# A change to a kernel

A Trainium2 kernel in raw Bass. Each change is traced through the code before it is run; then its result is given, and at the end why.

## The inputs

From the reference program:

~~~python
kernel_name = 'mk_adj_seq_d2_adj_r2_b2ab8b'
~~~

The reference program's inputs, by name, type and shape:

~~~text
x: float32 [16, 512, 256]
adj: float32 [16, 512, 512]
L0_gnn_Wq: float32 [256, 256]
L0_gnn_bq: float32 [256]
L0_gnn_Wk: float32 [256, 256]
L0_gnn_bk: float32 [256]
L0_gnn_Wc: float32 [256, 256]
L0_gnn_gamma: float32 [256]
L0_gnn_beta: float32 [256]
L1_gnn_Wq: float32 [256, 256]
L1_gnn_bq: float32 [256]
L1_gnn_Wk: float32 [256, 256]
L1_gnn_bk: float32 [256]
L1_gnn_Wv: float32 [256, 256]
L1_gnn_bv: float32 [256]
L1_gnn_Wo: float32 [256, 256]
L1_gnn_bo: float32 [256]
L1_gnn_gamma: float32 [256]
L1_gnn_beta: float32 [256]
~~~

## The kernel

This version passes the check below. Parts that the changes do not touch are left out, as marked.

~~~python
from contextlib import ExitStack
import concourse.bass as bass
from concourse import mybir
F32 = mybir.dt.float32
F32R = mybir.dt.float32r
BF16 = mybir.dt.bfloat16
ALU = mybir.AluOpType
ACT = mybir.ActivationFunctionType
AX = mybir.AxisListType
P = 128
HEADS = 8
QUADS_PER_GRAPH = 8
PER_GROUP = 4
GROUPS = HEADS // PER_GROUP
MASKED = -1e18
MAX_FLOOR = -1e17
ADJ_MIN = 1e-8
WEIGHT_BUFFERS = 3
LN_EPS = 1e-5
TINY = 1e-30
DMA = 16
class Phase:
    def __init__(self, t, i, j):
        self.t, self.i, self.j = t, i, j
# ... lines 25 to 39 stand in the diff
    ("max1", 1, 1), ("q0", 0), ("q0", 1), ("scores1", 0, 0), ("bias",), ("u", 0), ("reciprocal", 1, 2),
    ("scores1", 0, 1), ("u", 1), ("scores1", 1, 0), ("reciprocal", 1, 3), ("u", 2), ("max0", 0),
    ("normalise", 1), ("scores1", 1, 1), ("max0", 1), ("u", 3), ("high_output", 1), ("max0", 2),
    ("scores1", 2, 0), ("low_output", 1), ("max0", 3), ("max1", 1, 2), ("max1", 1, 3), ("scores1", 2, 1),
    ("floor",), ("project",), ("skip_back",), ("max1", 1, 4), ("max1", 1, 5), ("shift0",), ("max1", 1, 6),
    ("stats1",), ("max1", 1, 7), ("values1", 0), ("values1", 1), ("max1", 1, 8), ("max1", 1, 9),
    ("denominators1", 0), ("scores0", 0), ("scores0", 1), ("skip_back",), ("output",), ("scores0", 2),
    ("scores1", 3, 0), ("scores0", 3), ("norm1",), ("max1", 1, 10), ("residual",), ("max1", 1, 11),
    ("max1", 1, 12), ("denominators1", 1), ("denominators1", 2), ("max1", 1, 13), ("max1", 1, 14),
    ("max1", 1, 15), ("context0", 0), ("scores1", 3, 1), ("mrow1", 1), ("context0", 1), ("context0", 2),
    ("scores1", 4, 0), ("values1", 2), ("scores1", 4, 1), ("mask", 4, 0), ("context0", 3),
    ("scores1", 5, 0), ("denominators1", 3), ("sums_w", 0), ("stats0",), ("norm0",), ("reciprocal", 0, 0),
    ("values1", 3), ("denominators1", 4), ("reciprocal", 0, 1), ("scores1", 5, 1), ("sums_v", 0),
    ("transpose", 0), ("mask", 5, 0), ("scores1", 6, 0), ("values1", 4), ("transpose", 1),
    ("scores1", 6, 1), ("skip_front",), ("values1", 5), ("reciprocal", 0, 2), ("reciprocal", 0, 3),
    ("q1", 0), ("k1", 0), ("normalise", 0), ("scores1", 7, 0), ("denominators1", 5), ("max1", 0, 0),
    ("max1", 0, 1), ("max1", 0, 2), ("scores1", 7, 1), ("q1", 1), ("high_output", 0), ("max1", 0, 3),
    ("max1", 0, 4), ("max1", 0, 5), ("denominators1", 6), ("clip",), ("values1", 6), ("max1", 0, 6),
    ("max1", 0, 7), ("k1", 1), ("max1", 0, 8), ("denominators1", 7), ("max1", 0, 9), ("max1", 0, 10),
    ("values1", 7), ("max1", 0, 11), ("max1", 0, 12), ("max1", 0, 13), ("v", 0), ("max1", 0, 14),
# ... lines 60 to 82 stand in the diff
    n = sum(1 for q, _ in dve_masks(ph.kind) if q <= quad)
    return n if by_dve else 2 * quad + 2 - n
def masks_before(ph, by_dve):
    n = len(dve_masks("steady"))
    return ph.i * (n if by_dve else 2 * QUADS_PER_GRAPH - n)
MISC_BANKS = 4
MISC_DRAIN = {
    "q0": "dve", "u": "act", "max0": "dve", "scores0": "act",
    "context0": "dve", "transpose": "dve", "q1": "dve", "k1": "dve", "v": "act", "max1": "dve",
    "mrow1": "dve",
    "skip_back": None, "skip_front": None,
# ... lines 94 to 100 stand in the diff
def is_tail(stage):
    return stage[0] in TAIL or stage[:2] in (("reciprocal", GROUPS - 1), ("normalise", GROUPS - 1), ("high_output", GROUPS - 1), ("low_output", GROUPS - 1))
def stages(ph):
    def present(stage):
        if stage[0] == "prepare":
            return True
        return ph.tail if is_tail(stage) else ph.back if is_back(stage) else ph.front
    return [s for s in ORDERS[ph.kind] if present(s)]
class MiscBanks:
    def __init__(self, graphs):
        self.uses = {ph.kind: [s for s in stages(ph) if s[0] in MISC_DRAIN]
                     for ph in (Phase(None, None, 0), Phase(0, 1, 2), Phase(0, 1, None))}
        assert all(len(self.uses[k]) % MISC_BANKS == 0 for k in ("first", "steady"))
        assert all(MISC_DRAIN[s[0]] for k in ("first", "steady") for s in self.uses[k][-MISC_BANKS:])
        self.graphs = graphs
    @staticmethod
    def _number(uses, what):
        return sum(1 for s in uses if MISC_DRAIN[s[0]] and what in ("fill", MISC_DRAIN[s[0]]))
    def _base(self, ph, what):
        first, steady = (self._number(self.uses[k], what) for k in ("first", "steady"))
        if ph.kind == "first":
            return 0
        return (ph.i if ph.kind == "steady" else self.graphs - 1) * steady + first
    def bank(self, ph, *stage):
# ... lines 125 to 144 left out
        use = self.uses[self._kind_before(ph)][n]
# ... lines 146 to 149 left out
def two_layer_graph_attention(nc, x, x_t, adj_t, wq0, wk0, wc0, wq1_t, wk1_t, wv1_t, wo1_t,
                              channel_cols, channel_rows, out):
    B, N, D = x.shape
    T = N // P
    C = D // P
    DK = D // HEADS
# ... lines 156 to 166 left out
    with ExitStack() as ctx:
# ... lines 168 to 171 left out
        def sem(name):
            return ctx.enter_context(nc.semaphore(name))
# ... lines 174 to 177 left out
        minus_half = sb("minus_half", [P, T])
        eps = sb("eps", [P, T])
        scratch = sb("scratch", [P, 1])
        split_weights = [tuple(sb(n + part, [P, C, width], F32R) for part in ("_high", "_low"))
                         for n, width in (("A0", D), ("Wc0", D + 2), ("Wq1", D), ("Wk1", D), ("Wv1", D), ("Wo1", D))]
        A0, Wc0, Wq1, Wk1, Wv1, Wo1 = split_weights
# ... lines 184 to 188 left out
        spread = sb("spread", [P, 4, D])
        S_G0, S_RES, S_G1, S_B1 = range(4)
# ... lines 191 to 193 left out
        ABSENT = sb("ABSENT", [P, T, N], BF16)
        absent = sb("absent", [P, 1])
        Q0H, Q0L = (sb(n, [P, C, N], F32R) for n in ("Q0H", "Q0L"))
        U = sb("U", [P, T, 1 + D + 2])
# ... lines 198 to 219 left out
        PR = [sb(f"PR{n}", [P, PER_GROUP, N]) for n in range(WEIGHT_BUFFERS)]
        sums_v = sb("sums_v", [P, N])
        sums_w = sb("sums_w", [P, N])
# ... lines 223 to 227 left out
        OTH, OTL = (sb(n, [P, C, N], F32R) for n in ("OTH", "OTL"))
        res = sb("res", [P, T, D])
        z = sb("z", [P, T, D])
        st1 = sb("st1", [P, T, 6])
        mv1 = sb("mv1", [P, T, 2])
        ve1 = sb("ve1", [P, T])
        rstd1 = sb("rstd1", [P, T])
        WQT, WKT, BQ_WIDE = res[:, 0:C, :], res[:, C:2 * C, :], xn[:, 0:C, 0:P]
        MISC = [ps(f"misc{n}", [P, N]) for n in range(MISC_BANKS)]
        ST = [ps(f"scores{n}", [P, N]) for n in range(2)]
        PV = ps("values", [P, N])
        DEN = ps("denominators", [P, N])
# ... lines 240 to 283 left out
        stack_loaded = [sem(f"stack_loaded{g}") for g in range(GROUPS)]
        mrow_loaded = [sem(f"mrow_loaded{g}") for g in range(GROUPS)]
# ... lines 286 to 290 left out
        denominators_summed = sem("denominators_summed")
        values_out = sem("values_out")
        denominators_out = sem("denominators_out")
        normalised = sem("normalised")
        output_high = sem("output_high")
        output_low = sem("output_low")
        proj_filled = sem("proj_filled")
        z_added = sem("z_added")
        stats1_ready = sem("stats1_ready")
        rstd1_ready = sem("rstd1_ready")
        zn_ready = sem("zn_ready")
# ... lines 302 to 307 stand in the diff
        def misc_bank(ph, *stage):
            return MISC[misc.bank(ph, *stage)]
        def wait_drained(eng, ph, *stage):
            e = MISC_DRAIN[stage[0]]
            eng.wait_ge(misc_drained[e], misc.count(ph, e, *stage))
        def wait_filled(eng, ph, *stage):
            eng.wait_ge(misc_filled, misc.count(ph, "fill", *stage))
        def graph_of(ph, g):
            return ph.t if g == GROUPS - 1 else ph.i
# ... lines 317 to 322 stand in the diff
            with eng.Fori(1, B - 1) as i:
                step(Phase(i - 1, i, i + 1))
            step(Phase(B - 2, B - 1, None))
            step(Phase(B - 1, None, None))
        def follow(ph, do):
            for stage, *where in stages(ph):
                if stage in do:
                    do[stage](ph, *where)
        @block.sync
        def _(sp):
            def load_stacks(g, heads=range(PER_GROUP)):
                for h in heads:
                    part = slice(DK * h, DK * (h + 1))
                    for stack, parts in ((QS, (Q1H, Q1H, Q1L)), (KS, (K1H, K1L, K1H))):
                        for row, src in zip((HI_HI, HI_LO, LO_HI), parts):
                            sp.dma_start(stack[row:row + DK, PER_GROUP * g + h, :].bitcast(F32),
                                         src[part, g, :].bitcast(F32)).then_inc(stack_loaded[g], DMA)
            def load_mrow(g):
                row = QS[MROW:STACK, PER_GROUP * g:PER_GROUP * (g + 1), :].bitcast(F32)
                sp.dma_start(row.rearrange("o h (t q) -> o (h t) q", q=P),
                             nm1[g][:].bitcast(F32)).then_inc(mrow_loaded[g], DMA)
            def load_xt(j):
                sp.dma_start(XT, x_t[j].rearrange("(c p) n -> p c n", p=P)).then_inc(xt_loaded, DMA)
            def load_x(j):
                sp.dma_start(X[:], x[j].rearrange("(t p) e -> p t e", p=P)).then_inc(x_loaded, DMA)
            def load_adj(j):
                sp.dma_start(ADJ[:], adj_t[j].rearrange("(t p) q -> p t q", p=P)).then_inc(adj_loaded, DMA)
            def load_second_mrow(ph):
                wait_drained(sp, ph, "mrow1", 1)
                load_mrow(1)
            def store(i):
                sp.wait_ge(out_ready, i + 1)
                sp.dma_start(out[i].rearrange("(t p) e -> p t e", p=P), z[:]).then_inc(out_stored, DMA)
            def finish_front(ph):
                i, j = ph.i, ph.j
                sp.wait_ge(misc_drained["dve"], misc.count_before(ph, "k1", 0))
# ... lines 359 to 361 left out
                if ph.front:
                    sp.wait_ge(adj_clipped, i + 1)
                    load_adj(j)
                load_stacks(0, range(PER_GROUP // 2, PER_GROUP))
                sp.wait_ge(misc_drained["dve"], misc.count_before(ph, "mrow1", 0))
# ... lines 367 to 370 left out
            for w, src in zip(raw_weights[:2], (wq0, wk0)):
                sp.dma_start(w, src.rearrange("(c p) e -> p c e", p=P)).then_inc(folded_loaded, DMA)
            sp.dma_start(cols[:], channel_cols).then_inc(first_loaded, DMA)
            load_xt(0)
            sp.dma_start(raw_weights[RAW_C0], wc0.rearrange("(c p) e -> p c e", p=P)).then_inc(first_loaded, DMA)
            load_adj(0)
            for w, src in zip(raw_weights[3:], (wq1_t, wk1_t, wv1_t, wo1_t)):
                sp.dma_start(w, src.rearrange("(c p) e -> p c e", p=P)).then_inc(rest_loaded, DMA)
            sp.dma_start(rows, channel_rows).then_inc(rest_loaded, DMA)
            load_x(0)
            first = Phase(None, 0, 1)
            finish_front(first)
            load_second_mrow(first)
            with sp.Fori(1, B - 1) as i:
                ph = Phase(i - 1, i, i + 1)
                finish_front(ph)
                store(i - 1)
                load_second_mrow(ph)
            last = Phase(B - 2, B - 1, None)
# ... lines 390 to 397 stand in the diff
                before = misc.before(ph, *stage)
                if before is not None:
                    pe.wait_ge(misc_drained[before[0]], before[1])
                return misc_bank(ph, *stage)
            pe.wait_ge(ident_ready, 1)
            pe.wait_ge(folded_loaded, FOLDED_LOADS * DMA)
            for bank, raw in ((MISC[0], raw_weights[RAW_Q0]), (MISC[1], raw_weights[RAW_K0])):
                for e in range(C):
                    for c in range(C):
                        turn = pe.transpose(bank[:, D * e + P * c:D * e + P * (c + 1)],
                                            raw[:, c, P * e:P * (e + 1)], ident[:])
# ... lines 409 to 411 left out
            for c in range(C):
                for e in range(C):
                    fold = pe.matmul(MISC[2][:, D * c:D * (c + 1)], WQT[:, e, P * c:P * (c + 1)], WKT[:, e, :],
                                     start=(e == 0), stop=(e == C - 1))
            fold.then_inc(weights_folded, 1)
            pe.wait_ge(first_loaded, FIRST_LOADS * DMA)
# ... lines 418 to 425 left out
            for e in range(C):
                mm = pe.matmul(MISC[3][:, 2 * C:2 * C + 1], BQ_WIDE[:, e, :], cols[:, BK0, e:e + 1],
                               start=(e == 0), stop=(e == C - 1))
            mm.then_inc(biases_folded, 1)
            def prepare(ph, part):
                if part == 0:
                    pe.wait_ge(rest_loaded, REST_LOADS * DMA)
                    for n, w in enumerate(raw_weights[m] for m in SCALED):
                        for c in range(C):
                            for k in range(C):
                                mm = pe.matmul(ST[0][:, C * n + c:C * n + c + 1],
                                               w[:, k, P * c:P * (c + 1)], cols[:, B0, k:k + 1],
                                               start=(k == 0), stop=(k == C - 1))
                    mm.then_inc(bias_columns_filled, 1)
# ... lines 440 to 453 left out
            def products(weights, src):
                return [(w, s, k) for w, s in ((weights[0], src[0]), (weights[1], src[0]), (weights[0], src[1]))
                        for k in range(C)]
            def project(ph, stage, c, weights, src, wait_for=None):
                wait_for_weights(ph, weights, c == 0)
                bank = fill(ph, stage, c)
                terms = products(weights, src)
                for n, (w, s, k) in enumerate(terms):
                    if wait_for:
                        wait_for(s, k)
                    mm = pe.matmul(bank[:], w[:, k, P * c:P * (c + 1)], s[:, k, :],
                                   start=(n == 0), stop=(n == len(terms) - 1))
                mm.then_inc(misc_filled, 1)
            def context_rows(ph, t):
                wait_for_weights(ph, Wc0, t == 0)
                bank = fill(ph, "u", t)
                terms = products(Wc0, X_PARTS)
                for n, (w, s, k) in enumerate(terms):
                    mm = pe.matmul(bank[:, 0:D + 2], s[:, k, P * t:P * (t + 1)], w[:, k, :],
                                   start=(n == 0), stop=(n == len(terms) - 1))
                mm.then_inc(misc_filled, 1)
            def project_rows(ph, stage, m, weights, src):
                wait_for_weights(ph, weights, m == 0)
                bank = fill(ph, stage, m)
                terms = products(weights, src)
                for half in range(2):
                    t = 2 * m + half
                    for n, (w, s, k) in enumerate(terms):
                        mm = pe.matmul(bank[:, D * half:D * (half + 1)], s[:, k, P * t:P * (t + 1)],
                                       w[:, k, :], start=(n == 0), stop=(n == len(terms) - 1))
                mm.then_inc(misc_filled, 1)
            X_PARTS, XN_PARTS = (XTH, XTL), (XNH, XNL)
            def wait_for_weights(ph, weights, first):
                if ph.kind == "first" and first:
                    pe.wait_ge(weight_low, split_weights.index(weights) + 1)
            def q0(ph, c):
                def wait_for_x(part, k):
                    pe.wait_ge(xt_high if part is XTH else xt_low, ph.j * C + k + 1)
                project(ph, "q0", c, A0, X_PARTS, wait_for_x if c == 0 else None)
            def q1(ph, c):
# ... lines 494 to 496 left out
            def max0(ph, t):
                if t == 0:
                    wait_drained(pe, ph, "q0", 1)
                    pe.wait_ge(bias_built, ph.j + 1)
                bank = fill(ph, "max0", t)
# ... lines 502 to 504 left out
                for k in range(T):
                    mm = pe.matmul(bank[:, P * k:P * (k + 1)], ABSENT[:, k, q], masked_bf[:],
                                   start=False, stop=(k == T - 1))
                mm.then_inc(misc_filled, 1)
            def scores0(ph, k):
                bank = fill(ph, "scores0", k)
# ... lines 511 to 519 left out
                pe.matmul(bank[:], masked_bf[:], ABSENT[:, k, :], start=False, stop=True).then_inc(misc_filled, 1)
            def context0(ph, t):
                if t == 0:
                    wait_drained(pe, ph, "scores0", T - 1)
                bank = fill(ph, "context0", t)
                for k in range(T):
                    mm = pe.matmul(bank[:, 0:D + 1], P0[:, k, P * t:P * (t + 1)], U[:, k, 0:D + 1],
                                   start=(k == 0), stop=(k == T - 1))
                mm.then_inc(misc_filled, 1)
            def transpose(ph, c):
                bank = fill(ph, "transpose", c)
                for t in range(T):
                    if c == 0:
                        pe.wait_ge(xn_ready, ph.j * T + t + 1)
                    mm = pe.transpose(bank[:, P * t:P * (t + 1)], xn[:, t, P * c:P * (c + 1)], ident[:])
                mm.then_inc(misc_filled, 1)
            def max1(ph, g, n):
                if n == 0 and g == 0:
                    wait_drained(pe, ph, "k1", 0)
                elif n == 0:
                    pe.wait_ge(misc_drained["dve"], misc.count_before(ph, "k1", 1))
                bank = fill(ph, "max1", g, n)
                t, h = divmod(n, PER_GROUP)
                part = slice(DK * h, DK * (h + 1))
                pe.matmul(bank[:], Q1H[part, g, P * t:P * (t + 1)], K1H[part, g, :],
                          start=True, stop=True).then_inc(misc_filled, 1)
            def mrow1(ph, g):
                wait_drained(pe, ph, "max1", g, PER_GROUP * T - 1)
                pe.matmul(fill(ph, "mrow1", g)[0:MAXIMA, 0:P], mx1[:, g, :, :].rearrange("p h t -> p (h t)"),
                          ident[:], start=True, stop=True).then_inc(misc_filled, 1)
            def scores1(ph, quad, pair):
                g, k = divmod(quad, T)
                if k == 0 and pair == 0:
                    pe.wait_ge(stack_loaded[g], (ph.i + 1) * (STACK_DMAS * DMA))
                    pe.wait_ge(mrow_loaded[g], (ph.i + 1) * DMA)
# ... lines 555 to 561 left out
            def sums1(ph, quad, bank, first):
                g, k = divmod(quad, T)
                if quad == 0 and ph.tail:
                    pe.wait_ge(z_added, ph.t * 2 + (1 if bank is PV else 2))
# ... lines 566 to 572 left out
                if quad > 0 and k == 0:
                    pe.wait_ge(values_out if bank is PV else denominators_out, ph.i * GROUPS + g)
                for h in range(PER_GROUP):
                    c = DK * (PER_GROUP * g + h)
                    w = V[:, k, c:c + DK] if bank is PV else ones[:, 0:DK]
                    mm = pe.matmul(bank[DK * h:DK * (h + 1), :], w, PR[quad % WEIGHT_BUFFERS][:, h, :],
                                   start=(k == 0), stop=(k == T - 1))
                return mm
            def values_first(ph, quad):
                order = ORDERS[ph.kind]
                return order.index(("values1", quad)) < order.index(("denominators1", quad))
            def values1(ph, quad):
                sums1(ph, quad, PV, values_first(ph, quad)).then_inc(values_summed, 1)
            def denominators1(ph, quad):
                sums1(ph, quad, DEN, not values_first(ph, quad)).then_inc(denominators_summed, 1)
            def project_out(ph):
                terms = products(Wo1, (OTH, OTL))
                pe.wait_ge(output_high, ph.t * GROUPS + GROUPS)
                for t in range(T):
                    bank = (PV, DEN)[t // 2]
                    for n, (w, s, k) in enumerate(terms):
                        if t == 0 and s is OTL:
                            pe.wait_ge(output_low, ph.t * GROUPS + k + 1)
                        mm = pe.matmul(bank[:, D * (t % 2):D * (t % 2 + 1)], s[:, k, P * t:P * (t + 1)],
# ... lines 597 to 604 stand in the diff
                "v": lambda ph, n: project_rows(ph, "v", n, Wv1, XN_PARTS),
                "max1": max1, "mrow1": mrow1, "scores1": scores1, "values1": values1,
                "denominators1": denominators1, "project": project_out,
            }
            run(pe, lambda ph: follow(ph, do))
        @block.scalar
        def _(act):
            def weight_high_part(raw):
                act.copy(split_weights[raw - 1][0][:], raw_weights[raw]).then_inc(weight_high, 1)
            def prepare(ph, part):
                if part == 3:
                    folded_high()
                elif part == 1:
# ... lines 618 to 622 left out
                    for n, bank in enumerate(SPREAD_BANKS):
                        act.copy(spread[:, n, :], bank).then_inc(spread_ready, 1)
            act.wait_ge(weights_turned, 2)
            act.copy(WKT, MISC[1][:].rearrange("p (e i) -> p e i", e=C)).then_inc(turned_out["act"], 1)
            def folded_high():
                act.wait_ge(weights_folded, 1)
                act.copy(A0[0][:], MISC[2][:].rearrange("p (c e) -> p c e", c=C)).then_inc(weight_high, 1)
                act.wait_ge(biases_folded, 1)
                act.copy(Wc0[0][:, :, D:D + 1], MISC[3][:, 0:C].unsqueeze(2))
                act.copy(Wc0[0][:, :, 0:D], raw_weights[RAW_C0]).then_inc(weight_high, 1)
            def split(ph, c):
                if c == 0:
                    act.wait_ge(xt_loaded, ph.j * DMA + DMA)
                act.copy(XTH[:, c, :], XT[:, c, :]).then_inc(xt_high, 1)
            def hi(ph, stage, c, dst, bias):
# ... lines 638 to 640 left out
                act.activation(dst[:, c, :], misc_bank(ph, stage, c)[:], ACT.Identity,
                               bias=cols[:, bias, c:c + 1]).then_inc(hi_written, 1)
# ... lines 643 to 647 left out
            def context_rows(ph, t):
                wait_filled(act, ph, "u", t)
                act.copy(U[:, t, 1:1 + D + 2], misc_bank(ph, "u", t)[:, 0:D + 2]).then_inc(misc_drained["act"], 1)
            def floor(ph):
                wait_drained(act, ph, "u", T - 1)
                act.activation(bounds0[:, :, FLOOR], U[:, :, 1 + D], ACT.Identity,
                               bias=floor_bias[:, 0:1]).then_inc(floor0_ready, 1)
            def shift0(ph):
# ... lines 656 to 658 left out
            def exp0(ph, k):
                wait_filled(act, ph, "scores0", k)
                act.activation(P0[:, k, :], misc_bank(ph, "scores0", k)[:], ACT.Exp,
                               scale=SCALE0).then_inc(misc_drained["act"], 1)
            def exp1(ph, quad, pair):
                if quad >= WEIGHT_BUFFERS and pair == 0:
                    act.wait_ge(values_summed, ph.i * QUADS + quad - WEIGHT_BUFFERS + 1)
                    act.wait_ge(denominators_summed, ph.i * QUADS + quad - WEIGHT_BUFFERS + 1)
                for n in range(2):
                    h = 2 * pair + n
                    act.wait_ge(scores_filled, ph.i * TILES + PER_GROUP * quad + h + 1)
                    act.activation(PR[quad % WEIGHT_BUFFERS][:, h, :], ST[n][:], ACT.Exp,
                                   scale=SCALE1).then_inc(exp_done, 1)
            def copy_values(ph, g):
                act.wait_ge(values_summed, ph.i * QUADS + (g + 1) * T)
                if g > 0 or ph.tail:
                    act.wait_ge(output_low, ph.i * GROUPS + g)
                act.copy(sums_v[:], PV[:]).then_inc(values_out, 1)
            def copy_denominators(ph, g):
                act.wait_ge(denominators_summed, ph.i * QUADS + (g + 1) * T)
                if g > 0 or ph.tail:
                    act.wait_ge(normalised, ph.i * GROUPS + g)
                act.copy(sums_w[:], DEN[:]).then_inc(denominators_out, 1)
# ... lines 682 to 687 stand in the diff
            do = {
                "prepare": prepare, "split": split,
                "q0": lambda ph, c: hi(ph, "q0", c, Q0H, BQ0),
                "u": context_rows, "floor": floor, "shift0": shift0,
                "scores0": exp0, "transpose": xn_high,
                "q1": lambda ph, c: hi(ph, "q1", c, Q1H, BQ1),
# ... lines 694 to 700 stand in the diff
        def _(dve):
            FRONT_STEPS = 2 * T
            BACK_STEPS = GROUPS * T
            dve.memset(ones[:], 1.0).then_inc(consts_set, 1)
            dve.memset(ones_r[:].bitcast(F32), 1.0).then_inc(consts_set, 1)
            for part in Wc0:
                dve.memset(part[:, :, D + 1:D + 2].bitcast(F32), 0.0).then_inc(consts_set, 1)
            dve.memset(minus_half[:], -0.5).then_inc(consts_set, 1)
            dve.memset(eps[:], LN_EPS).then_inc(consts_set, 1)
            dve.memset(U[:, :, 0:1], 1.0).then_inc(consts_set, 1)
            dve.memset(bv_wide, 0.0).then_inc(consts_set, 1)
            dve.wait_ge(ident_ready, 1)
            dve.tensor_scalar(masked_bf[:], ident[:], MASKED, None, ALU.mult).then_inc(ident_ready, 1)
            dve.wait_ge(weights_turned, 1)
            dve.tensor_copy(WQT, MISC[0][:].rearrange("p (e i) -> p e i", e=C)).then_inc(turned_out["dve"], 1)
            dve.wait_ge(first_loaded, FIRST_LOADS * DMA)
            dve.wait_ge(consts_set, CONSTS)
            for e in range(C):
                dve.tensor_scalar(BQ_WIDE[:, e, :], ones[:], cols[:, BQ0, e:e + 1], None, ALU.mult).then_inc(bias_widened, 1)
            def weight_low_part(raw):
                high, low = split_weights[raw - 1]
                dve.wait_ge(weight_high, raw)
                dve.tensor_tensor(low[:], raw_weights[raw], high[:].bitcast(F32), ALU.subtract)\
                   .then_inc(weight_low, 1)
            def folded_low():
                dve.wait_ge(weight_high, 1)
                dve.tensor_tensor(A0[1][:], MISC[2][:].rearrange("p (c e) -> p c e", c=C), A0[0][:].bitcast(F32),
                                  ALU.subtract).then_inc(weight_low, 1)
                dve.wait_ge(weight_high, 2)
                dve.tensor_copy(cols[:, BQ0, :], MISC[3][:, C:2 * C]).then_inc(query_bias_ready, 1)
# ... lines 731 to 733 left out
                dve.tensor_tensor(Wc0[1][:, :, 0:D], raw_weights[RAW_C0], Wc0[0][:, :, 0:D].bitcast(F32),
                                  ALU.subtract).then_inc(weight_low, 1)
            def prepare(ph, part):
                if part == 3:
                    folded_low()
                elif part == 0:
# ... lines 740 to 744 left out
                    for c in range(C):
                        dve.tensor_scalar(bv_wide[:, c, :], bv_wide[:, c, :], cols[:, BV1, c:c + 1], None,
                                          ALU.add).then_inc(bv_widened, 1)
                    for n in SCALED:
                        raw = raw_weights[n]
                        for c in range(C):
                            dve.tensor_scalar(raw[:, c, :], raw[:, c, :], cols[:, G0, c:c + 1], None,
                                              ALU.mult).then_inc(weight_scaled, 1)
# ... lines 753 to 755 left out
            def split(ph, c):
                dve.wait_ge(xt_high, ph.j * C + c + 1)
                dve.tensor_tensor(XTL[:, c, :], XT[:, c, :], XTH[:, c, :].bitcast(F32),
                                   ALU.subtract).then_inc(xt_low, 1)
# ... lines 760 to 762 left out
            def xn_low(ph, c):
                wait_high(ph, "transpose", c)
                dve.tensor_tensor(XNL[:, c, :], misc_bank(ph, "transpose", c)[:],
                                  XNH[:, c, :].bitcast(F32), ALU.subtract).then_inc(misc_drained["dve"], 1)
            def lo(ph, stage, c, dst, hi_part, bias):
                wait_high(ph, stage, c)
                dve.scalar_tensor_tensor(out=dst[:, c, :], in0=misc_bank(ph, stage, c)[:],
                                         scalar=cols[:, bias, c:c + 1], in1=hi_part[:, c, :].bitcast(F32),
                                         op0=ALU.add, op1=ALU.subtract).then_inc(misc_drained["dve"], 1)
            def clip(ph):
# ... lines 773 to 775 left out
            def bias(ph):
                dve.wait_ge(adj_loaded, ph.j * DMA + DMA)
                dve.tensor_scalar(ABSENT[:], ADJ[:], 0.0, None, ALU.is_equal, ALU.add,
                                  accum_out=absent[:]).then_inc(bias_built, 1)
            def mask(ph, quad, pair):
                dve.wait_ge(adj_clipped, ph.i + 1)
                dve.wait_ge(exp_done, ph.i * TILES + PER_GROUP * quad + 2 * pair + 2)
                w, clipped = mask_operands(quad, pair)
                dve.tensor_tensor(w, w, clipped, ALU.mult).then_inc(masked_dve, 1)
            def max0(ph, t):
                wait_filled(dve, ph, "max0", t)
                dve.tensor_reduce(bounds0[:, t, MAXIMUM:MAXIMUM + 1], misc_bank(ph, "max0", t)[:], AX.X,
                                  ALU.max, negate=True).then_inc(misc_drained["dve"], 1)
            def shift0(ph):
                wait_drained(dve, ph, "max0", T - 1)
                dve.wait_ge(floor0_ready, ph.j + 1)
                dve.tensor_reduce(nm0[:], bounds0[:], AX.X, ALU.min).then_inc(nm0_ready, 1)
            def max1(ph, g, n):
                t, h = divmod(n, PER_GROUP)
                wait_filled(dve, ph, "max1", g, n)
                dve.tensor_reduce(mx1[:, g, h, t:t + 1], misc_bank(ph, "max1", g, n)[:], AX.X,
                                  ALU.max, negate=True).then_inc(misc_drained["dve"], 1)
            def mrow1(ph, g):
                wait_filled(dve, ph, "mrow1", g)
                dve.tensor_copy(nm1[g][:], misc_bank(ph, "mrow1", g)[0:MAXIMA, 0:P])\
                   .then_inc(misc_drained["dve"], 1)
            def context0(ph, t):
                base = ph.j * FRONT_STEPS
                bank = misc_bank(ph, "context0", t)
                wait_filled(dve, ph, "context0", t)
                if t == 0:
                    dve.wait_ge(x_loaded, ph.j * DMA + DMA)
                dve.tensor_scalar(den0[:, t:t + 1], bank[:, 0:1], TINY, None, ALU.max).then_inc(front_step, 1)
                dve.wait_ge(front_step, base + 2 * t + 1)
                dve.reciprocal(rden0[:, t:t + 1], den0[:, t:t + 1]).then_inc(front_step, 1)
# ... lines 811 to 814 left out
                wait_drained(dve, ph, "context0", t)
                dve.bn_stats(st0[:, t, :], X[:, t, :]).then_inc(stats_step, 1)
            def stats0(ph):
                dve.wait_ge(stats_step, ph.j * T + T)
                dve.memset(scratch[:], 0.0)
                for t in range(T):
                    dve.bn_aggr(mv0[:, t, :], st0[:, t, :]).then_inc(stats0_ready, 1)
            def norm0(ph):
                dve.wait_ge(rstd0_ready, ph.j + 1)
                if ph.back:
                    dve.wait_ge(res_ready, ph.i + 1)
                for t in range(T):
                    dve.tensor_scalar(xn[:, t, :], X[:, t, :], mv0[:, t, 0:1], rstd0[:, t:t + 1],
                                      ALU.subtract, ALU.mult).then_inc(xn_ready, 1)
            def reciprocal(ph, g, part):
                if part == 0:
                    dve.wait_ge(denominators_out, graph_of(ph, g) * GROUPS + g + 1)
                q = slice(P * part, P * (part + 1))
                dve.reciprocal(sums_w[:, q], sums_w[:, q]).then_inc(back_step, 1)
            def normalise(ph, g):
                dve.wait_ge(back_step, graph_of(ph, g) * BACK_STEPS + (g + 1) * T)
                dve.wait_ge(values_out, graph_of(ph, g) * GROUPS + g + 1)
                dve.tensor_tensor(sums_v[:], sums_v[:], sums_w[:], ALU.mult).then_inc(normalised, 1)
            def low_output(ph, g):
                dve.wait_ge(output_high, graph_of(ph, g) * GROUPS + g + 1)
                dve.tensor_tensor(OTL[:, g, :], sums_v[:], OTH[:, g, :].bitcast(F32),
                                  ALU.subtract).then_inc(output_low, 1)
            def add_residual(ph):
                dve.wait_ge(res_ready, ph.t + 1)
                dve.wait_ge(out_stored, ph.t * DMA + 1)
                for n, bank in enumerate((PV, DEN)):
                    dve.wait_ge(proj_filled, ph.t * 2 + n + 1)
                    dve.tensor_tensor(z[:, 2 * n:2 * n + 2, :], bank[:].rearrange("p (t e) -> p t e", t=2),
                                      res[:, 2 * n:2 * n + 2, :], ALU.add).then_inc(z_added, 1)
            def stats1(ph):
                dve.wait_ge(z_added, ph.t * 2 + 2)
                for t in range(T):
                    dve.bn_stats(st1[:, t, :], z[:, t, :]).then_inc(tail_step, 1)
                dve.wait_ge(tail_step, ph.t * T + T)
                dve.memset(scratch[:], 0.0)
                for t in range(T):
                    dve.bn_aggr(mv1[:, t, :], st1[:, t, :]).then_inc(stats1_ready, 1)
            def norm1(ph):
                dve.wait_ge(rstd1_ready, ph.t + 1)
# ... lines 859 to 865 stand in the diff
                "stats0": stats0, "norm0": norm0, "stats1": stats1,
                "transpose": xn_low,
                "q1": lambda ph, c: lo(ph, "q1", c, Q1L, Q1H, BQ1),
                "k1": lambda ph, c: lo(ph, "k1", c, K1L, K1H, BK1),
                "max1": max1, "mrow1": mrow1, "reciprocal": reciprocal, "normalise": normalise, "low_output": low_output,
                "project": add_residual,
                "norm1": norm1,
            }
            run(dve, lambda ph: follow(ph, do))
        @block.gpsimd
        def _(pool):
            POOL_STEPS0 = 1
            POOL_STEPS1 = 2
            pool.memset(z[:, 0, 0:1], 0.0).then_inc(out_stored, 1)
# ... lines 880 to 886 left out
            def prepare(ph, part):
# ... lines 888 to 891 left out
            def residual(ph):
                pool.wait_ge(xn_ready, ph.i * T + T)
                pool.tensor_tensor(res[:], xn[:], all_rows(S_G0), ALU.mult).then_inc(res_step, 1)
                pool.wait_ge(res_step, ph.i + 1)
                pool.tensor_tensor(res[:], res[:], all_rows(S_RES), ALU.add).then_inc(res_ready, 1)
            def rstd(var, ve, dst, step_sem, before, done):
                pool.tensor_tensor(ve[:], var, eps[:], ALU.add).then_inc(step_sem, 1)
                pool.wait_ge(step_sem, before + 1)
                pool.tensor_tensor(dst[:], ve[:], minus_half[:], ALU.pow).then_inc(done, 1)
            def mask(ph, quad, pair):
                if (quad, pair) in dve_masks(ph.kind):
                    return
                if quad == 0 and pair == 0:
                    pool.wait_ge(adj_clipped, ph.i + 1)
                pool.wait_ge(exp_done, ph.i * TILES + PER_GROUP * quad + 2 * pair + 2)
                w, clipped = mask_operands(quad, pair)
                pool.tensor_tensor(w, w, clipped, ALU.mult).then_inc(masked_pool, 1)
            def rstd0_of(ph):
                pool.wait_ge(stats0_ready, ph.j * T + T)
                rstd(mv0[:, :, 1], ve0, rstd0, pool_step0, ph.j * POOL_STEPS0, rstd0_ready)
                pool.wait_ge(xn_ready, ph.j * T + T)
            def rstd1_of(ph):
                pool.wait_ge(stats1_ready, ph.t * T + T)
                rstd(mv1[:, :, 1], ve1, rstd1, pool_step1, ph.t * POOL_STEPS1, rstd1_ready)
                pool.wait_ge(zn_ready, ph.t * T + T)
            def output(ph):
                pool.wait_ge(zn_ready, ph.t * T + T)
# ... lines 919 to 925 stand in the diff
    import numpy as np
    import concourse.bacc as bacc
    from concourse.bass_utils import run_bass_kernel_spmd
    nc = bacc.Bacc("TRN2", target_bir_lowering=False, num_devices=1)
    arrays, args = {}, []
    def give(name, a):
        a = np.ascontiguousarray(a)
        arrays[name] = a
        args.append(nc.dram_tensor(name, a.shape, mybir.dt.from_np(a.dtype), kind="ExternalInput").ap())
    x, adj = np.asarray(inputs["x"]), np.asarray(inputs["adj"])
    give("x", x)
# ... lines 937 to 949 left out
~~~

## The check

Each version is built for the chip and then run in the instruction-level simulator with its race detector on. The run must end, and the outputs must be finite and agree with the reference within bounds. A version can fail by a data race, a semaphore race, a deadlock, NaN or inf, wrong values, a read of memory that it has not written, or a refusal by the build. The simulator fills memory that was never written with NaN and refuses most reads of bytes that still belong to an earlier tile. The race detector takes semaphore waits and drains, with what follows from them, as order. Queue order serves between TensorE's matmuls and transposes, except in the row-tile case below; on another engine it does not order a compute instruction's write after an earlier compute instruction's read, whatever the distance. It also counts as data races, when nothing orders them, two engines on one PSUM bank and 32-partition quadrant, reads included; two matmuls from different row tiles of one tiling mode into one bank and quadrant; and two Pool instructions in which different Q7 cores both read or both write the same 16 partitions, the cores being counted from each operand's start partition. A wait on an engine's compute instruction covers its earlier compute instructions. Most reads of SBUF or PSUM bytes last written under another tensor's name are refused, padding included.

## Change 1, to the kernel above

~~~diff
--- before.py
+++ after.py
@@ -25,15 +25,14 @@
         self.tail, self.back, self.front = (n is not None for n in (t, i, j))
         self.kind = ("steady" if self.front else "last") if self.back else ("first" if self.front else "end")
 FIRST = [
-    ("split", 0), ("split", 1), ("prepare", 3), ("bias",), ("q0", 0), ("q0", 1), ("u", 0), ("u", 1), ("u", 2), ("max0", 0),
-    ("skip_front",), ("max0", 1), ("max0", 2), ("max0", 3), ("u", 3), ("floor",), ("shift0",),
-    ("scores0", 0), ("scores0", 1), ("prepare", 0), ("scores0", 2), ("scores0", 3), ("prepare", 1),
-    ("context0", 0), ("context0", 1), ("context0", 2), ("context0", 3), ("stats0",), ("norm0",),
-    ("transpose", 0), ("transpose", 1), ("prepare", 2), ("q1", 0), ("k1", 0), ("max1", 0, 0),
-    ("max1", 0, 1), ("max1", 0, 2), ("max1", 0, 3), ("q1", 1), ("max1", 0, 4), ("v", 0), ("max1", 0, 5),
-    ("clip",), ("max1", 0, 6), ("max1", 0, 7), ("max1", 0, 8), ("max1", 0, 9), ("max1", 0, 10),
-    ("max1", 0, 11), ("max1", 0, 12), ("k1", 1), ("max1", 0, 13), ("max1", 0, 14), ("max1", 0, 15),
-    ("v", 1), ("mrow1", 0),
+    ("split", 0), ("split", 1), ("prepare", 3), ("q0", 0), ("bias",), ("q0", 1), ("u", 0), ("clip",), ("u", 1), ("u", 2),
+    ("max0", 0), ("max0", 1), ("u", 3), ("max0", 2), ("floor",), ("max0", 3), ("shift0",), ("scores0", 0),
+    ("scores0", 1), ("prepare", 0), ("scores0", 2), ("scores0", 3), ("prepare", 1), ("context0", 0),
+    ("context0", 1), ("context0", 2), ("context0", 3), ("stats0",), ("norm0",), ("transpose", 0),
+    ("transpose", 1), ("q1", 0), ("k1", 0), ("max1", 0, 0), ("skip_front",), ("max1", 0, 1), ("max1", 0, 2),
+    ("max1", 0, 3), ("max1", 0, 4), ("max1", 0, 5), ("max1", 0, 6), ("q1", 1), ("max1", 0, 7),
+    ("prepare", 2), ("max1", 0, 8), ("max1", 0, 9), ("max1", 0, 10), ("max1", 0, 11), ("max1", 0, 12),
+    ("max1", 0, 13), ("v", 0), ("v", 1), ("max1", 0, 14), ("max1", 0, 15), ("k1", 1), ("mrow1", 0),
 ]
 SCHEDULE = [
     ("reciprocal", 1, 0), ("skip_back",), ("split", 0), ("split", 1), ("max1", 1, 0), ("reciprocal", 1, 1),
@@ -60,23 +59,27 @@
     ("sums_w", 1), ("max1", 0, 15), ("low_output", 0), ("v", 1), ("mrow1", 0), ("sums_v", 1),
 ]
 LAST = [
-    ("max1", 1, 0), ("reciprocal", 1, 0), ("reciprocal", 1, 1), ("reciprocal", 1, 2), ("scores1", 0, 0),
-    ("scores1", 0, 1), ("high_output", 1), ("reciprocal", 1, 3), ("max1", 1, 1), ("max1", 1, 2),
-    ("normalise", 1), ("mask", 0, 1), ("max1", 1, 3), ("scores1", 1, 0), ("max1", 1, 4), ("max1", 1, 5),
-    ("scores1", 1, 1), ("scores1", 2, 0), ("low_output", 1), ("max1", 1, 6), ("max1", 1, 7), ("max1", 1, 8),
-    ("max1", 1, 9), ("scores1", 2, 1), ("project",), ("scores1", 3, 0), ("stats1",), ("denominators1", 0),
-    ("max1", 1, 10), ("denominators1", 1), ("norm1",), ("values1", 0), ("max1", 1, 11), ("max1", 1, 12),
-    ("denominators1", 2), ("max1", 1, 13), ("output",), ("max1", 1, 14), ("scores1", 3, 1), ("values1", 1),
-    ("values1", 2), ("max1", 1, 15), ("mask", 3, 0), ("residual",), ("mrow1", 1), ("scores1", 4, 0),
-    ("scores1", 4, 1), ("scores1", 5, 0), ("mask", 3, 1), ("values1", 3), ("scores1", 5, 1), ("mask", 4, 0),
-    ("mask", 4, 1), ("mask", 5, 0), ("denominators1", 3), ("sums_v", 0), ("sums_w", 0), ("scores1", 6, 0),
-    ("reciprocal", 0, 0), ("values1", 4), ("reciprocal", 0, 1), ("denominators1", 4), ("scores1", 6, 1),
-    ("values1", 5), ("scores1", 7, 0), ("mask", 6, 0), ("denominators1", 5), ("reciprocal", 0, 2),
-    ("scores1", 7, 1), ("values1", 6), ("reciprocal", 0, 3), ("mask", 7, 0), ("denominators1", 6),
-    ("high_output", 0), ("denominators1", 7), ("mask", 7, 1), ("values1", 7), ("normalise", 0),
-    ("sums_v", 1), ("sums_w", 1), ("low_output", 0),
+    ("reciprocal", 1, 0), ("max1", 1, 0), ("reciprocal", 1, 1), ("max1", 1, 1), ("max1", 1, 2),
+    ("scores1", 0, 0), ("reciprocal", 1, 2), ("reciprocal", 1, 3), ("normalise", 1), ("scores1", 0, 1),
+    ("scores1", 1, 0), ("max1", 1, 3), ("max1", 1, 4), ("low_output", 1), ("max1", 1, 5), ("max1", 1, 6),
+    ("high_output", 1), ("scores1", 1, 1), ("project",), ("mask", 2, 0), ("scores1", 2, 0),
+    ("scores1", 2, 1), ("denominators1", 0), ("stats1",), ("values1", 0), ("max1", 1, 7),
+    ("denominators1", 1), ("max1", 1, 8), ("norm1",), ("scores1", 3, 0), ("max1", 1, 9), ("output",),
+    ("scores1", 3, 1), ("values1", 1), ("max1", 1, 10), ("max1", 1, 11), ("max1", 1, 12), ("max1", 1, 13),
+    ("max1", 1, 14), ("values1", 2), ("max1", 1, 15), ("denominators1", 2), ("mrow1", 1), ("mask", 3, 0),
+    ("scores1", 4, 0), ("scores1", 4, 1), ("mask", 3, 1), ("residual",), ("scores1", 5, 0), ("mask", 4, 0),
+    ("scores1", 5, 1), ("values1", 3), ("denominators1", 3), ("mask", 4, 1), ("sums_w", 0), ("mask", 5, 0),
+    ("scores1", 6, 0), ("sums_v", 0), ("denominators1", 4), ("reciprocal", 0, 0), ("mask", 6, 0),
+    ("reciprocal", 0, 1), ("scores1", 6, 1), ("values1", 4), ("denominators1", 5), ("reciprocal", 0, 2),
+    ("scores1", 7, 0), ("reciprocal", 0, 3), ("scores1", 7, 1), ("normalise", 0), ("mask", 7, 0),
+    ("denominators1", 6), ("mask", 7, 1), ("high_output", 0), ("denominators1", 7), ("low_output", 0),
+    ("values1", 5), ("values1", 6), ("sums_w", 1), ("values1", 7), ("sums_v", 1),
 ]
-ORDERS = {"first": FIRST, "steady": SCHEDULE, "last": LAST, "end": SCHEDULE}
+END = [
+    ("part", 0), ("part", 1), ("low", 0), ("part", 2), ("low", 1), ("part", 3), ("low", 2), ("sum", 0),
+    ("low", 3), ("sum", 1), ("sum", 2), ("sum", 3), ("finish", 0), ("finish", 1),
+]
+ORDERS = {"first": FIRST, "steady": SCHEDULE, "last": LAST, "end": END}
 def dve_masks(kind):
     return [s[1:] for s in ORDERS[kind] if s[0] == "mask"]
 def masks(ph, by_dve, quad):
@@ -94,7 +97,7 @@
 }
 BACK = ("residual", "mask", "scores1", "values1", "denominators1", "sums_v", "sums_w",
         "reciprocal", "normalise", "high_output", "low_output", "skip_back")
-TAIL = ("project", "stats1", "norm1", "output")
+TAIL = ("project", "stats1", "norm1", "output", "part", "low", "sum", "finish")
 SPLIT = ("q0", "transpose", "q1", "k1")
 def is_back(stage):
     return stage[0] in BACK or stage[:2] in (("max1", 1), ("mrow1", 1))
@@ -302,6 +305,19 @@
         res_ready = sem("res_ready")
         out_ready = sem("out_ready")
         out_stored = sem("out_stored")
+        part_inverted = sem("part_inverted")
+        part_normalised = sem("part_normalised")
+        part_high = sem("part_high")
+        part_low = sem("part_low")
+        tile_projected = sem("tile_projected")
+        tile_added = sem("tile_added")
+        tile_stats_step = sem("tile_stats_step")
+        tile_stats_ready = sem("tile_stats_ready")
+        pair_variance = sem("pair_variance")
+        pair_rstd = sem("pair_rstd")
+        tile_normed = sem("tile_normed")
+        pair_scaled = {"pool": sem("pair_scaled_pool"), "dve": sem("pair_scaled_dve")}
+        pair_ready = {"pool": sem("pair_ready_pool"), "dve": sem("pair_ready_dve")}
         FOLDED_LOADS, FIRST_LOADS, REST_LOADS = 2, 1 + 1, 4 + 1
         CONSTS = 9
         block = ctx.enter_context(nc.Block())
@@ -317,6 +333,8 @@
         def mask_operands(quad, pair):
             w = PR[quad % WEIGHT_BUFFERS][:, 2 * pair:2 * pair + 2, :]
             return w, CLIP[:, quad % T, :].unsqueeze(1).broadcast_to([P, 2, N])
+        def pair_rows(n):
+            return spread[:, n, :].unsqueeze(1).broadcast_to([P, 2, D])
         def run(eng, step):
             step(Phase(None, None, 0))
             step(Phase(None, 0, 1))
@@ -390,8 +408,11 @@
             finish_front(last)
             store(B - 2)
             load_second_mrow(last)
-            store(B - 1)
-            sp.wait_ge(out_stored, B * DMA + 1)
+            for half, e in enumerate(("pool", "dve")):
+                sp.wait_ge(pair_ready[e], 1)
+                ts = slice(2 * half, 2 * half + 2)
+                sp.dma_start(out[B - 1].rearrange("(t p) e -> p t e", p=P)[:, ts, :], z[:, ts, :]).then_inc(out_stored, DMA)
+            sp.wait_ge(out_stored, (B + 1) * DMA + 1)
         @block.tensor
         def _(pe):
             def fill(ph, *stage):
@@ -597,8 +618,18 @@
                                        w[:, k, :], start=(n == 0), stop=(n == len(terms) - 1))
                     if t % 2:
                         mm.then_inc(proj_filled, 1)
+            def project_tile(ph, t):
+                if t == 0:
+                    pe.wait_ge(output_low, ph.t * GROUPS + GROUPS - 1)
+                pe.wait_ge(part_low, t + 1)
+                bank = (PV, DEN)[t // 2]
+                terms = products(Wo1, (OTH, OTL))
+                for n, (w, s, k) in enumerate(terms):
+                    mm = pe.matmul(bank[:, D * (t % 2):D * (t % 2 + 1)], s[:, k, P * t:P * (t + 1)],
+                                   w[:, k, :], start=(n == 0), stop=(n == len(terms) - 1))
+                mm.then_inc(tile_projected, 1)
             do = {
-                "prepare": prepare, "q0": q0,
+                "prepare": prepare, "q0": q0, "low": project_tile,
                 "u": context_rows, "max0": max0, "scores0": scores0, "context0": context0,
                 "transpose": transpose, "q1": q1,
                 "k1": lambda ph, c: project(ph, "k1", c, Wk1, XN_PARTS),
@@ -682,6 +713,10 @@
             def high_output(ph, g):
                 act.wait_ge(normalised, graph_of(ph, g) * GROUPS + g + 1)
                 act.copy(OTH[:, g, :], sums_v[:]).then_inc(output_high, 1)
+            def part_high_output(ph, t):
+                act.wait_ge(part_normalised, t + 1)
+                q = slice(P * t, P * (t + 1))
+                act.copy(OTH[:, GROUPS - 1, q], sums_v[:, q]).then_inc(part_high, 1)
             def xn_high(ph, c):
                 wait_filled(act, ph, "transpose", c)
                 act.copy(XNH[:, c, :], misc_bank(ph, "transpose", c)[:]).then_inc(hi_written, 1)
@@ -694,7 +729,7 @@
                 "k1": lambda ph, c: hi(ph, "k1", c, K1H, BK1),
                 "v": lambda ph, n: rows_out(ph, "v", n, V),
                 "scores1": exp1, "sums_v": copy_values, "sums_w": copy_denominators,
-                "high_output": high_output,
+                "high_output": high_output, "part": part_high_output,
             }
             run(act, lambda ph: follow(ph, do))
         @block.vector
@@ -859,7 +894,46 @@
                 for t in range(T):
                     dve.tensor_scalar(z[:, t, :], z[:, t, :], mv1[:, t, 0:1], rstd1[:, t:t + 1],
                                       ALU.subtract, ALU.mult).then_inc(zn_ready, 1)
+            def invert_and_normalise(ph, t):
+                if t == 0:
+                    dve.wait_ge(denominators_out, ph.t * GROUPS + GROUPS)
+                q = slice(P * t, P * (t + 1))
+                dve.reciprocal(sums_w[:, q], sums_w[:, q]).then_inc(part_inverted, 1)
+                if t == 0:
+                    dve.wait_ge(values_out, ph.t * GROUPS + GROUPS)
+                dve.wait_ge(part_inverted, t + 1)
+                dve.tensor_tensor(sums_v[:, q], sums_v[:, q], sums_w[:, q], ALU.mult).then_inc(part_normalised, 1)
+            def part_low_output(ph, t):
+                dve.wait_ge(part_high, t + 1)
+                q = slice(P * t, P * (t + 1))
+                dve.tensor_tensor(OTL[:, GROUPS - 1, q], sums_v[:, q], OTH[:, GROUPS - 1, q].bitcast(F32),
+                                  ALU.subtract).then_inc(part_low, 1)
+            def add_and_measure(ph, t):
+                if t == 0:
+                    dve.wait_ge(res_ready, ph.t + 1)
+                    dve.wait_ge(out_stored, ph.t * DMA + 1)
+                dve.wait_ge(tile_projected, t + 1)
+                bank = (PV, DEN)[t // 2]
+                dve.tensor_tensor(z[:, t, :], bank[:, D * (t % 2):D * (t % 2 + 1)], res[:, t, :],
+                                  ALU.add).then_inc(tile_added, 1)
+                dve.wait_ge(tile_added, t + 1)
+                dve.bn_stats(st1[:, t, :], z[:, t, :]).then_inc(tile_stats_step, 1)
+                dve.wait_ge(tile_stats_step, t + 1)
+                dve.memset(scratch[:], 0.0)
+                dve.bn_aggr(mv1[:, t, :], st1[:, t, :]).then_inc(tile_stats_ready, 1)
+            def finish(ph, half):
+                dve.wait_ge(pair_rstd, half + 1)
+                for t in range(2 * half, 2 * half + 2):
+                    dve.tensor_scalar(z[:, t, :], z[:, t, :], mv1[:, t, 0:1], rstd1[:, t:t + 1],
+                                      ALU.subtract, ALU.mult).then_inc(tile_normed, 1)
+                if half == 1:
+                    dve.wait_ge(tile_normed, T)
+                    pair = z[:, 2:4, :]
+                    dve.tensor_tensor(pair, pair, pair_rows(S_G1), ALU.mult).then_inc(pair_scaled["dve"], 1)
+                    dve.wait_ge(pair_scaled["dve"], 1)
+                    dve.tensor_tensor(pair, pair, pair_rows(S_B1), ALU.add).then_inc(pair_ready["dve"], 1)
             do = {
+                "part": invert_and_normalise, "low": part_low_output, "sum": add_and_measure, "finish": finish,
                 "prepare": prepare, "split": split, "clip": clip, "bias": bias,
                 "q0": lambda ph, c: lo(ph, "q0", c, Q0L, Q0H, BQ0),
                 "mask": mask, "max0": max0, "shift0": shift0, "context0": context0,
@@ -919,7 +993,20 @@
                 pool.tensor_tensor(z[:], z[:], all_rows(S_G1), ALU.mult).then_inc(pool_step1, 1)
                 pool.wait_ge(pool_step1, ph.t * POOL_STEPS1 + 2)
                 pool.tensor_tensor(z[:], z[:], all_rows(S_B1), ALU.add).then_inc(out_ready, 1)
-            do = {"prepare": prepare, "residual": residual, "scores1": mask, "stats0": rstd0_of,
+            def finish(ph, half):
+                if half == 0:
+                    for h in range(2):
+                        ts = slice(2 * h, 2 * h + 2)
+                        pool.wait_ge(tile_stats_ready, 2 * h + 2)
+                        pool.tensor_tensor(ve1[:, ts], mv1[:, ts, 1], eps[:, ts], ALU.add).then_inc(pair_variance, 1)
+                        pool.wait_ge(pair_variance, h + 1)
+                        pool.tensor_tensor(rstd1[:, ts], ve1[:, ts], minus_half[:, ts], ALU.pow).then_inc(pair_rstd, 1)
+                    pool.wait_ge(tile_normed, 2)
+                    pair = z[:, 0:2, :]
+                    pool.tensor_tensor(pair, pair, pair_rows(S_G1), ALU.mult).then_inc(pair_scaled["pool"], 1)
+                    pool.wait_ge(pair_scaled["pool"], 1)
+                    pool.tensor_tensor(pair, pair, pair_rows(S_B1), ALU.add).then_inc(pair_ready["pool"], 1)
+            do = {"finish": finish, "prepare": prepare, "residual": residual, "scores1": mask, "stats0": rstd0_of,
                   "stats1": rstd1_of, "output": output}
             run(pool, lambda ph: follow(ph, do))
 def kernel(**inputs):
~~~

### Trace

1. Diff inventory.
 - FIRST reordered: "clip", "bias", "skip_front", "prepare" 2, `("k1", 1)` and the v stages move.
 - LAST reordered; dve masks are now (2,0),(3,0),(3,1),(4,0),(4,1),(5,0),(6,0),(7,0),(7,1).
 - New END list; `ORDERS["end"]` becomes END; TAIL gains part, low, sum, finish.
 - Thirteen new names of semaphores (the last two are pairs).
 - `pair_rows(n)`: spread broadcast to [P,2,D].
 - sp: the last store is split in two halves of z; final wait `(B + 1) * DMA + 1`.
 - pe: `project_tile`, banks PV and DEN, semaphore `tile_projected`.
 - act: `part_high_output`, OTH[:, 1, q].
 - dve: `invert_and_normalise`, `part_low_output`, `add_and_measure`, `finish`.
 - pool: `finish`, ve1, rstd1, z[:, 0:2].

2. FIRST, bank count. Uses: q0 2, u 4, max0 4, scores0 4, context0 4, transpose 2, q1 2, k1 2, v 2, max1 16, mrow1 1, skip_front 1 = 44, a multiple of 4. The last four are max1 14, max1 15, k1 1, mrow1 0, all with a drain. Both asserts hold.

3. FIRST, dependences. Does clip let ADJ be reloaded before bias has read it? `load_adj(j)` waits adj_clipped; bias is earlier on dve and a wait covers earlier instructions. `("k1", 1)` still precedes `("mrow1", 0)`, on whose drain sp waits. Prepare 2 now follows q1 0 and k1 0. What part 2 does, and what the raw weights alias, stand in left-out lines; nothing printed shows a fault.

4. LAST, masks and buffers. Mask quads are ascending, as `masks` needs. Quad 3 exp wants quad 0 summed: denominators1 0 and values1 0 precede `("scores1", 3, 0)`. Quad 4 wants quad 1: values1 1 precedes. Quad 5: values1 2 and denominators1 2 precede. Quad 6: both sums of quad 3 precede. Quad 7: denominators1 4 and values1 4 precede. Values 5, 6, 7 at the end gate no exp.

5. LAST, possible cycle. `("low_output", 1)` stands before `("high_output", 1)`. dve blocks on output_high; act reaches it after exp of scores1 0 0, 0 1 and 1 0. PE issues those after max1 0 to 2, all drained by dve before low_output. No cycle. Mask (2,0) precedes scores1 2,0: dve waits for act and PE, whose "project" needs only low_output 1, already issued. Pool waits zn_ready in stats1; before norm1 dve needs max1 7 and 8; PE in between needs quad 0 and 1 masks, which pool did before stats1. It proceeds.

6. LAST, end. sums_w 1 waits normalised ph.i*2+1, given by normalise 0. sums_v 1 waits output_low ph.i*2+1, given by low_output 0. The PV and DEN copies complete before values_out and denominators_out reach (B-1)*2+2.

7. END, kind and dispatch. Phase(B-1, None, None) has kind "end"; all its stages are in TAIL, so all are present. ph.t = B-1.

8. END, part and low. For t=0 dve waits denominators_out >= 2B, inverts sums_w[0:128], waits values_out >= 2B and part_inverted >= 1, multiplies, increments part_normalised. act waits 1 and writes OTH[:, 1, 0:128]. dve waits part_high 1, writes OTL, part_low 1. Were old readers of OTH and OTL done? PE's LAST projection read them, and dve waited both proj_filled increments in `add_residual`; act is ordered behind dve by part_normalised. Closed.

9. END, project_tile. t=0: output_low >= 2(B-1)+1, which the LAST low_output 0 supplies; part_low >= 1. Writes PV[:, 0:256]. t=1: part_low >= 2, writes PV[:, 256:512]. t=2, 3: DEN likewise. N=512 fp32 is 2048 bytes, so PV is exactly one bank and DEN one bank. Does start=True in tile 1 hurt tile 0? Tile 0's group has ended, and the Trainium skill's PSUM page says first_mm clears bits and not data. Values stay.

10. END, who reads the bank meanwhile? dve order: part0, part1, low0, part2, low1, part3, low2, sum0, low3, sum1, sum2, sum3. At sum0 dve does `dve.wait_ge(tile_projected, t + 1)`, that is >= 1, then reads `bank[:, D * (t % 2):...]` = PV[:, 0:256]. low1 has already raised part_low to 2, so PE may be inside tile 1, with six matmuls into PV[:, 256:512] on all 128 partitions. Is tile 1 ordered before the read? Its increment makes tile_projected 2, and sum0 waits only for 1. Is the read ordered before tile 1? Tile 1 waits only part_low 2, raised before sum0 was issued. Neither way is there an edge.

11. Do disjoint columns excuse it? The Trainium skill's PSUM page says TensorE writing and VectorE reading one bank and quadrant collide even at disjoint columns, and to guard by bank. The check counts this as a data race. The older path incremented proj_filled only `if t % 2`, so a whole bank was finished before dve read it; the new path loses that.

12. Same pattern at sum2: it waits tile_projected >= 3 and reads DEN[:, 0:256], while tile 3 writes DEN[:, 256:512] after part_low 4, raised by low3 before sum2. Unordered again. Sum1 waits 2 and sum3 waits 4, each with its bank complete, so they are sound.

13. Statistics. tile_added t+1 gates bn_stats, tile_stats_step gates bn_aggr. Pool waits tile_stats_ready 2 and 4, computes rstd1 pairs; dve finish waits pair_rstd 1, 2. Pool scales z[:, 0:2] after tile_normed >= 2; dve scales z[:, 2:4] after tile_normed >= 4. Disjoint bytes and SBUF operands on pool.

14. sp: B-1 earlier stores plus 2 halves give (B+1)*16, plus pool's 1: matches the final wait. z was free: sum0 waits out_stored (B-1)*16+1.

15. Weighing. No deadlock or wrong count appears in the printed lines. The unordered PE write and dve read on bank PV (step 10), repeated on DEN, lacks any edge on every schedule. The forecast is a data race of the PSUM bank kind, met in the END phase at sum 0.

Verdict before the run: it fails with a data race (chance of passing: 7 in 100).

### Result

The version failed with a data race.

~~~text
PsumBankConflict: PSUM bank conflict (core 0): DVE READ(values) and the earlier PE WRITE(values) both use PSUM bank 6, partitions 0-31, and nothing orders them: the earlier instruction is PE instruction #5117 and engine DVE is only synchronized with PE instructions through #5111.
Prior Instruction I-1912 :  PE Matmult out=[dt.float32@values_set+256:[[512, 128], [1, 256]]] in=[dt.float32r@Wo1_high_set+256:[[512, 128], [1, 256]], dt.float32r@OTL_set+640:[[1024, 128], [1, 128]]] start_tensor_calc=False stop_tensor_calc=True tile_size=(128, 128) tile_position=(0, 0)  update:S[tile_projected]++1
Current Instruction I-3329 : DVE TensorTensor wait:S[tile_projected]>=1 out=[dt.float32@z_set:[[1024, 128], [1, 256]]] in=[dt.float32@values_set:[[512, 128], [1, 256]], dt.float32@res_set:[[1024, 128], [1, 256]]] op=AluOpType.add  update:S[tile_added]++1
~~~

## Trying a fix

Step 10 found it: DVE read `values_set` on `tile_projected>=1`, the end of tile 0 at PE #5111, while #5117 ends tile 1 at `values_set+256` in bank 6. Step 12's `sum` 2 on DEN needs the same: `add_and_measure` must wait for its bank's last tile.

~~~diff
--- before.py
+++ after.py
@@ -913,5 +913,5 @@
                     dve.wait_ge(res_ready, ph.t + 1)
                     dve.wait_ge(out_stored, ph.t * DMA + 1)
-                dve.wait_ge(tile_projected, t + 1)
+                dve.wait_ge(tile_projected, 2 * (t // 2) + 2)
                 bank = (PV, DEN)[t // 2]
                 dve.tensor_tensor(z[:, t, :], bank[:, D * (t % 2):D * (t % 2 + 1)], res[:, t, :],
~~~

Sums 0 and 1 now wait for 2, sums 2 and 3 for 4, so no matmul into a bank is left when DVE reads it; tiles 2 and 3 use DEN while DVE reads PV. The risk is a deadlock, but `low` 1 precedes `sum` 0 and `low` 3 precedes `sum` 2 in END, so each count is reachable. A later fault in the new statistics, scaling or split store could still show; their waits trace as closed. Chance of passing: 91 in 100.

The patched version passed the check.

The pass confirms that waiting for 2 before sums 0 and 1, and 4 before sums 2 and 3, orders every pair; the patched version was not run on a chip. The patch cures the fault. It gives up adding tile 0 during tile 1's matmuls, and tile 2 during tile 3's, while tile 2 may still overlap the adds from PV. To keep that overlap, the tiles would need separate banks, in `project_tile` and `add_and_measure`.

## Why change 1 failed

The deciding rule is in the check and on the Trainium skill's PSUM page: TensorE and VectorE on one bank and quadrant need order even at disjoint columns.

The old `project_out` incremented `proj_filled` only `if t % 2`, after the bank was complete, and `add_residual` waited for that count. On a chip, accesses that overlap in time raise `PSUM_COLLISION` and can return wrong read data; the failed version was not run on a chip.

The trace in hindsight. The trace's forecast was right, and step 10 decided it.

Step 5 is false where it says PE's "project" "needs only low_output 1": `project_out` first executes `pe.wait_ge(output_high, ph.t * GROUPS + GROUPS)`. ACT's `("high_output", 1)` supplies that before `("project",)`, so the no-cycle finding stands.

Step 12's second conflict, `sum` 2 reading DEN while tile 3 may write it, follows from the code but was not reported; the patched version closes it with the wait for 4. Step 3 left the weight preparation on left-out lines; the patched version keeps that order.

To carry over. When a per-bank completion signal is split into per-tile signals so that a consumer starts earlier, check that TensorE cannot still be writing a later tile in the same PSUM bank and 32-partition quadrant while VectorE or ScalarE reads the first, even at disjoint columns.
